# A change to a kernel

A Trainium2 kernel in raw Bass. Each change is traced through the code before it is run; then its result is given, and at the end why.

## The inputs

From the reference program:

~~~python
kernel_name = 'mk_seq_preln_d1_jaxref_r4_85541d'
_drawn_inputs = setup_inputs
def setup_inputs(seed: int=0):
    np.random.seed(seed)
    _w = jnp.asarray
    def _L0_attn_setup():
        import jax, jax.numpy as jnp
        import numpy as np
        B, T, D, H = (64, 128, 256, 256)
        key = jax.random.key(seed)
        k1, k2, k3 = jax.random.split(key, 3)
        scale = 0.02
        return {'x': jax.random.normal(k1, (B, T, D), dtype=jnp.float32), 'Wi': jax.random.normal(k2, (H, D), dtype=jnp.float32) * scale, 'bi': jnp.zeros((H,), dtype=jnp.float32), 'Wh': jax.random.normal(k3, (H, H), dtype=jnp.float32) * scale, 'bh': jnp.zeros((H,), dtype=jnp.float32)}
    _L0_attn_in = _L0_attn_setup()
    def _L0_ffn_setup():
        import jax, jax.numpy as jnp
        import numpy as np
        B, T, D = (4, 512, 256)
        H, DH, E, SEL = (8, 64, 5, 2)
        def _topk_mask(logits, k):
            _, idx = jax.lax.top_k(logits, k)
            return jnp.sum(jax.nn.one_hot(idx, logits.shape[-1], dtype=logits.dtype), axis=-2)
        key = jax.random.key(seed)
        ks = jax.random.split(key, 7)
        s = 0.02
        x = jax.random.normal(ks[0], (B, T, D), dtype=jnp.float32)
        Wq = jax.random.normal(ks[1], (D, H * DH), dtype=jnp.float32) * s
        Wk = jax.random.normal(ks[2], (D, H * DH), dtype=jnp.float32) * s
        Ws = jax.random.normal(ks[3], (D, H * E), dtype=jnp.float32) * s
        Wd = jax.random.normal(ks[4], (D, H * E), dtype=jnp.float32) * s
        Wv = jax.random.normal(ks[5], (E, D, DH), dtype=jnp.float32) * s
        Wo = jax.random.normal(ks[6], (E, DH, D), dtype=jnp.float32) * s
        return {'x': x, 'Wq': Wq, 'Wk': Wk, 'Ws': Ws, 'Wd': Wd, 'Wv': Wv, 'Wo': Wo}
    _L0_ffn_in = _L0_ffn_setup()
    _d = {'L0_attn_x': _L0_attn_in['x'], 'L0_attn_Wi': _L0_attn_in['Wi'], 'L0_attn_bi': _L0_attn_in['bi'], 'L0_attn_Wh': _L0_attn_in['Wh'], 'L0_attn_bh': _L0_attn_in['bh'], 'L0_ffn_Wq': _L0_ffn_in['Wq'], 'L0_ffn_Wk': _L0_ffn_in['Wk'], 'L0_ffn_Ws': _L0_ffn_in['Ws'], 'L0_ffn_Wd': _L0_ffn_in['Wd'], 'L0_ffn_Wv': _L0_ffn_in['Wv'], 'L0_ffn_Wo': _L0_ffn_in['Wo']}
    _x0 = _d['L0_attn_x']
    _d['L0_attn_x'] = jax.random.normal(jax.random.fold_in(jax.random.key(seed), 1), (2, 2048, 256), dtype=_x0.dtype)
    del _x0
    return _d
def setup_inputs(seed=0):
    import zlib
    import numpy as np
    out = dict(_drawn_inputs(seed))
    spreads = {'L0_attn_bi': (0.0, 0.1), 'L0_attn_bh': (0.0, 0.1)}
    factors = {'L0_ffn_Wq': 8.0,
     'L0_ffn_Wk': 8.0,
     'L0_ffn_Ws': 7.448,
     'L0_ffn_Wd': 5.795,
     'L0_ffn_Wv': 2.752,
     'L0_ffn_Wo': 2.773}
    for name, (base, spread) in spreads.items():
        noise = np.random.default_rng([zlib.crc32(name.encode()), seed]).standard_normal(out[name].shape)
        drawn = base * np.exp(spread * noise) if base else spread * noise
        out[name] = jnp.asarray(drawn.astype(out[name].dtype))
    for name, factor in factors.items():
        out[name] = (out[name] * factor).astype(out[name].dtype)
    return out
~~~

## The kernel

This version passes the check below. Parts that the changes do not touch are left out, as marked.

~~~python
from contextlib import ExitStack
import concourse.bass as bass
from concourse import mybir
F32 = mybir.dt.float32
F32R = mybir.dt.float32r
I32 = mybir.dt.int32
ALU = mybir.AluOpType
ACT = mybir.ActivationFunctionType
AX = mybir.AxisListType
P = 128
B, T, D = 2, 2048, 256
DC = D // P
H, DH, E, SEL = 8, 64, 5, 2
EPS = 1e-5
C = P // B
L = T // C
WARM = 16
TOLERANCE = 2.0 ** -21
JT = T // P
XV = E * DH
GL = 2 * H * E
PAIRS = H // 2
def build(nc, x, wi_t, wh_t, bi, bh, wq, wk, w_tok, wo, out):
    dram = {
        name: nc.dram_tensor(name, shape, F32, kind="Internal").ap()
# ... lines 26 to 31 left out
    with ExitStack() as ctx:
        ident = ctx.enter_context(nc.sbuf_tensor("ident", [P, P], F32))
        gates = ctx.enter_context(nc.sbuf_tensor("gates", [P, B * JT, 2 * H, E], F32))
        prepare(nc, dram, x, wi_t, wh_t, bi, bh, w_tok, ident, gates)
        attend(nc, dram, wq, wk, wo, ident, gates, out)
def rsqrt(v, link, y, var, tmp, tmp_bits, var_bits, y_bits):
    link(v.tensor_scalar(tmp_bits, var_bits, 1, None, ALU.logical_shift_right))
    link(v.tensor_scalar(y_bits, tmp_bits, -1.0, float(0x5F3759DF), ALU.mult, ALU.add))
    for _ in range(3):
        link(v.tensor_tensor(tmp, y, y, ALU.mult))
        link(v.tensor_tensor(tmp, tmp, var, ALU.mult))
        link(v.tensor_scalar(tmp, tmp, -0.5, 1.5, ALU.mult, ALU.add))
        link(v.tensor_tensor(y, y, tmp, ALU.mult))
def prepare(nc, dram, x, wi_t, wh_t, bi, bh, w_tok, ident, gates):
    with ExitStack() as ctx:
        def sb(name, shape, dt=F32):
            return ctx.enter_context(nc.sbuf_tensor(name, shape, dt))
        def psum(name):
            return ctx.enter_context(nc.psum_tensor(name, [P, 512], F32))
        def sem(name):
            return ctx.enter_context(nc.semaphore(name))
# ... lines 53 to 91 left out
        G = L // 4
        GROUPS = [2, 3, 0, 1]
        GJ = G // 2
        ROUTED = [(0, GJ), (GJ, 2 * GJ), (2 * GJ, 3 * GJ), (3 * GJ, JT - 1), (JT - 1, JT)]
        PARTS = [(0, G // 2), (G // 2, G), (G, 2 * G), (2 * G, 3 * G), (3 * G, L)]
        PAIR_ORDER = [j for g in GROUPS for j in range(g * G // 2, (g + 1) * G // 2)]
        count = [0]
        def logit_of(t):
            return logit[:, (t % B) * JT + t // B].rearrange("p g e -> p (g e)")
        def counted(ins):
            count[0] += 1
            ins.then_inc(dve, 1)
        def link(ins):
            counted(ins)
            nc.vector.wait_ge(dve, count[0])
# ... lines 107 to 119 left out
        with nc.Block() as block:
# ... lines 121 to 149 left out
            def _(pool):
                nc.gpsimd.memset(ident[:], 0.0).then_inc(ident_zero, 1)
                pool.wait_ge(ident_zero, 1)
                nc.gpsimd.affine_select(out=ident[:], in_=ident[:], compare_op=ALU.not_equal, fill=1.0,
                                        base=0, pattern=[[-1, P]], channel_multiplier=1).then_inc(ident_ok, 1)
                for e in range(E):
                    nc.gpsimd.memset(rank[:, :, :, e], float(e)).then_inc(ranks_zero, 1)
                for n, (lo, hi) in enumerate(PARTS):
                    pool.wait_ge(norm2_known, n + 1)
                    for s in range(lo, hi):
                        nc.gpsimd.tensor_scalar(xn[:, s, :], x_sb[:, s, :], mean[:, s:s + 1], rstd[:, s:s + 1],
                                                ALU.subtract, ALU.mult).then_inc(norm2, 1)
# ... lines 162 to 182 left out
                def start_states(steps):
                    dve_eng.wait_ge(h_ready, 2 * steps)
                    for k in range(DC):
                        last = v.tensor_copy(
                            h_t[:, k, 0, :].rearrange("p (b c) -> p b c", b=B)[:, :, 1:C],
                            h_t[:, k, L, :].rearrange("p (b c) -> p b c", b=B)[:, :, 0:C - 1])
                        last.then_inc(started, 1)
# ... lines 190 to 243 left out
                def transpose_pair(n, j, normed, done):
                    for s2 in range(2):
                        for k in range(DC):
                            last = nc.tensor.transpose(
                                normed[n % 2][:, (2 * k + s2) * P:(2 * k + s2 + 1) * P],
                                xn[:, 2 * j + s2, k * P:(k + 1) * P], ident[:])
                    last.then_inc(done, 1)
                def transposes1(lo, hi):
                    for n in range(lo, hi):
                        pe.wait_ge(norm1, 2 * n + 2)
                        if n >= 2 and n - 2 < 2 * GJ:
                            pe.wait_ge(tp1_act, n - 1)
                        elif n >= 2 and n % 2 == 0:
                            pe.wait_ge(tp1_act, 2 * GJ + (n - 2 * GJ) // 2)
                        elif n >= 2:
                            pe.wait_ge(tp1_dve, (n - 2 * GJ) // 2)
                        transpose_pair(n, PAIR_ORDER[n], tp, tp1)
                def x_part(q, s, alone=False):
                    for m in range(DC):
                        for k in range(DC):
                            last = nc.tensor.matmul(z[q % 2][m][:, 0:P], wi_sb[:, k, m * P:(m + 1) * P],
                                                    xn_t[:, k, s, :], start=(k == 0),
                                                    stop=alone and k == DC - 1)
                        if alone:
                            last.then_inc(z_ready, 1)
                def h_part(parity, steps, slot):
                    for k in range(DC):
                        pe.wait_ge(h_ready, steps * 2 - 1 + k)
                        for m in range(DC):
                            last = nc.tensor.matmul(z[parity][m][:, 0:P], wh_sb[:, k, m * P:(m + 1) * P],
                                                    h_t[:, k, slot, :], start=False, stop=(k == DC - 1))
                            if k == DC - 1:
                                last.then_inc(z_ready, 1)
                def sweep(steps):
                    with pe.Fori(0, L // 2 - 1) as i:
                        h_part(0, i * 2 + steps, i * 2)
                        x_part(1, i * 2 + 1)
                        h_part(1, i * 2 + (steps + 1), i * 2 + 1)
                        x_part(0, i * 2 + 2)
                    h_part(0, steps + (L - 2), L - 2)
                    x_part(1, L - 1)
                    h_part(1, steps + (L - 1), L - 1)
# ... lines 286 to 321 left out
                def back_to_rows(s):
                    if s >= 2:
                        pe.wait_ge(added, s - 1)
                    for k in range(DC):
                        last = nc.tensor.transpose(tp[s % 2][:, k * P:(k + 1) * P], h_t[:, k, s + 1, :],
                                                   ident[:])
                    last.then_inc(back, 1)
                def token_products(j):
                    pe.wait_ge(tp2_out, 2 * (j + 1))
                    for b in range(B):
                        t = 2 * j + b
                        if t >= 4:
                            pe.wait_ge(tok_out, 3 * (t - 3))
                        for k in range(DC):
                            last = nc.tensor.matmul(z[j % 2][b][:, 0:XV + GL], x2_t[:, k, b, j * P:(j + 1) * P],
                                                    w_tok_sb[:, k, :], start=(k == 0), stop=(k == DC - 1))
                        last.then_inc(tok, 1)
# ... lines 339 to 353 left out
            def _(act):
                def transposed1(n):
                    act.wait_ge(tp1, n + 1)
                    nc.scalar.activation(xn_t[:, :, 2 * PAIR_ORDER[n]:2 * PAIR_ORDER[n] + 2, :],
                                         tp[n % 2][:].rearrange("p (k s n) -> p k s n", k=DC, s=2),
                                         ACT.Copy).then_inc(tp1_act, 1)
# ... lines 360 to 362 left out
                def step(parity, steps, slot):
                    for m in range(DC):
                        act.wait_ge(z_ready, steps * 2 + m + 1)
                        nc.scalar.activation(h_t[:, m, slot, :], z[parity][m][:, 0:P], ACT.Tanh,
                                             bias=bias[:, m:m + 1]).then_inc(h_ready, 1)
# ... lines 368 to 388 left out
                for j in range(JT + 1):
                    if j < JT:
                        act.wait_ge(tp2, j + 1)
                        for k in range(DC):
                            nc.scalar.activation(
                                x2_t[:, k, :, j * P:(j + 1) * P].rearrange("p b (s c) -> p b s c", s=2),
                                tk[j % 2][:, 2 * k * P:2 * (k + 1) * P].rearrange("p (s b c) -> p b s c", s=2, b=B),
                                ACT.Copy).then_inc(tp2_out, 1)
                    for b in range(B if j else 0):
                        t = 2 * (j - 1) + b
                        products = z[(j - 1) % 2][b]
                        act.wait_ge(tok, t + 1)
                        nc.scalar.activation(weight[:, b * JT + j - 1, :], products[:, XV:XV + H * E], ACT.Exp,
                                             scale=-1.0).then_inc(tok_out, 1)
                        nc.scalar.activation(logit_of(t), products[:, XV:XV + GL], ACT.Copy).then_inc(tok_out, 1)
                        if t >= 2:
                            act.wait_ge(xv_stored[t % 2], 16 * (t // 2))
                        nc.scalar.activation(tok_sb[:, t % 2, :], products[:, 0:XV], ACT.Copy
                                             ).then_inc(tok_out, 1)
SCALE = DH ** -0.5
CH = 512
NCH = T // CH
ROWS = 2 * JT
UNITS = JT // 2
PBUF = 3
LAG_T = 2
LAG_AV = 6
AV_STEPS = JT // 4
HEAD = LAG_AV
FIRST_SLOTS = range(0, HEAD)
OWN_SLOTS = range(HEAD, ROWS)
NEXT_SLOTS = range(ROWS, ROWS + HEAD)
DVE_UNITS = 3
QUERY_SLOT = {9: 0, 17: 1, 25: 2}
LAST_U = UNITS - 2
TURN = [("k", 0), ("e", 0), ("k", 1), ("e", 1), ("k", 2), ("k", 3),
        ("t", ROWS - 2, 0), ("av", 2, 0), ("t", ROWS - 2, 1), ("t", ROWS - 2, 2), ("av", 2, 1), ("t", ROWS - 2, 3),
        ("t", ROWS - 1, 0), ("av", 3, 0), ("t", ROWS - 1, 1), ("t", ROWS - 1, 2), ("av", 3, 1), ("t", ROWS - 1, 3),
        ("q", 3)]
AHEAD_OF_ALL = [*(("k", n) for n in range(NCH)), *(("q", n) for n in range(NCH))]
def transposes_in(slot):
    return None if slot < LAG_T or slot in (ROWS, ROWS + 1) else slot - LAG_T
def product_in(slot):
    if slot < HEAD or slot >= ROWS + 4:
        return None, None
    return (UNITS - 1, slot - ROWS) if slot >= ROWS else ((slot - HEAD) // 4, (slot - HEAD) % 4)
def output_in(slot):
    n = slot - LAG_AV - 4
    if slot == ROWS:
        return UNITS - 2
    if slot == ROWS + 4:
        return UNITS - 1
    return n // 4 if 0 <= n and slot < ROWS and n % 4 == 0 else None
def copier(t, g):
    two = t in (ROWS - 2, ROWS - 1) or product_in(t + LAG_T)[0] is None
    return "dve" if g == 1 or (g == 3 and two) else "act"
def buffer_of(r):
    return r % ROWS % PBUF
def former_row(r):
    return max(q for q in range(r) if buffer_of(q) == buffer_of(r))
class Ring:
    def __init__(self, slots, turn, before=None):
        self.use, self.act, self.dve = {}, {}, {}
        self.before = before.totals() if before else (0, 0, 0)
        for slot in slots:
# ... lines 454 to 467 left out
        self.key = {n: key for key, n in self.use.items()}
    def add(self, key, act, dve):
        self.use[key] = len(self.use)
        if act:
            self.act[key] = len(self.act)
        if dve:
            self.dve[key] = len(self.dve)
    def totals(self):
        return len(self.use), len(self.act), len(self.dve)
def attend(nc, dram, wq, wk, wo, ident, gates, out):
    AHEAD = Ring(FIRST_SLOTS, AHEAD_OF_ALL)
    BODY = Ring([*OWN_SLOTS, *NEXT_SLOTS], TURN, before=AHEAD)
    A_USE, A_ACT, A_DVE = AHEAD.totals()
    N_USE, N_ACT, N_DVE = BODY.totals()
    assert A_USE % 2 == 0 and N_USE % 2 == 0
    with ExitStack() as ctx:
        def sb(name, shape, dt=F32):
            return ctx.enter_context(nc.sbuf_tensor(name, shape, dt))
        def psum(name, n):
            return ctx.enter_context(nc.psum_tensor(name, [P, n], F32))
        def sem(name):
            return ctx.enter_context(nc.semaphore(name))
# ... lines 490 to 505 left out
        o_t = sb("o_t", [P, 2, 2 * P])
# ... lines 507 to 510 left out
        ring = [psum(f"ring{p}", CH) for p in range(2)]
        av = [psum(f"av{p}", CH) for p in range(2)]
# ... lines 513 to 516 left out
        used, act_out, dve_out = sem("used"), sem("act_out"), sem("dve_out")
        keys, keys_upper, keys_lower = sem("keys"), sem("keys_upper"), sem("keys_lower")
        k_in, q_in = [sem(f"k_in{c}") for c in range(NCH // 2)], [sem(f"q_in{c}") for c in range(NCH)]
        scored, s_out, exp_out = sem("scored"), sem("s_out"), sem("exp_out")
        av_done, av_out = sem("av_done"), sem("av_out")
# ... lines 522 to 526 left out
        def experts_first(n):
            flat = probs[:].rearrange("p a n -> p (a n)")
            return flat[:, 2 * n * XV:2 * (n + 1) * XV].rearrange("p (j e k) -> p j e k", j=2, e=E)
        x1_in, projected, finished, out_in = sem("x1_in"), sem("projected"), sem("finished"), sem("out_in")
        def weigh(e, n, link, experts, to, scratch):
            for h in range(2):
                g_w = gate_v[:, 2 * n:2 * n + 2, h, :].unsqueeze(3).to_broadcast([P, 2, E, DH])
                link(e.tensor_tensor(scratch, experts, g_w, ALU.mult))
                out_h = to[:, 2 * n:2 * n + 2, h, :]
                for k in range(1, E):
                    left = scratch[:, :, 0, :] if k == 1 else out_h
                    ins = e.tensor_tensor(out_h, left, scratch[:, :, k, :], ALU.add)
                    if h == 0 or k < E - 1:
                        link(ins)
            return ins
        def keys_bank(n):
            return s_ps[n // 2][:, (n % 2) * CH:(n % 2 + 1) * CH]
        class Counts:
            def __init__(self, eng, ring_no, b=None, hp=None):
                self.eng, self.ring, self.b = eng, ring_no, b
                self.p = None if b is None else b * PAIRS + hp
            def wait(self, semaphore, n, per_pair, per_seq=0, before=0):
                v = n + before
                if self.p is not None:
                    v = self.p * per_pair + v
                    if per_seq:
                        v = v + self.b * per_seq
                self.eng.wait_ge(semaphore, v)
            def of_turn(self, semaphore, n, each):
                self.wait(semaphore, n, each, 0, 0 if self.p is None else each)
            def used(self, key):
                self.wait(used, self.ring.use[key] + 1, N_USE, JT, self.ring.before[0])
            def act_copied(self, key):
                self.wait(act_out, self.ring.act[key] + 1, N_ACT, JT, self.ring.before[1])
            def dve_copied(self, key):
                self.wait(dve_out, self.ring.dve[key] + 1, N_DVE, 0, self.ring.before[2])
            def copied(self, key):
                if key in self.ring.dve:
                    self.dve_copied(key)
                else:
                    self.act_copied(key)
            def row_copied(self, t):
                self.act_copied(("t", t, 2 if copier(t, 3) == "dve" else 3))
                self.dve_copied(("t", t, 3 if copier(t, 3) == "dve" else 1))
        with nc.Block() as block:
            @block.sync
            def _(sp):
                def load_weights(head_pair):
                    for n, w in enumerate((wk, wq)):
                        sp.dma_start(w_pair[:, :, n, :],
                                     w.rearrange("(k p) n -> p k n", p=P)[:, :, bass.ds(head_pair * P, P)]
                                     ).then_inc(w_in, 16)
                def load_chunk(seq, c):
                    sp.dma_start(xc[:, c], dram["x2t_dram"][:, :, bass.ds(seq, 1), c * CH:(c + 1) * CH]
                                 .rearrange("p k o n -> p k (o n)")).then_inc(x_in[c], 16)
                def load_values(seq, n):
                    sp.dma_start(xv_c[:, n % 2],
                                 dram["xv_dram"][bass.ds(seq, 1), 2 * n:2 * n + 2]
                                 .rearrange("o j p (e k) -> p (o j) e k", e=E)).then_inc(xv_in[n % 2], 16)
                top, bottom = slice(0, DH), slice(DH, P)
                OTHER_HALVES = ((0, bottom, top), (1, top, bottom))
                def lower_queries(c, n):
                    c.dve_copied(("q", n))
                    cs = slice(n * CH, (n + 1) * CH)
                    for h, to, of in OTHER_HALVES:
                        sp.dma_start(q_s[to, h, cs].bitcast(F32), q_low[of, n % 2, :].bitcast(F32)
                                     ).then_inc(q_in[n], 16)
                def twice_keys(c, n):
                    c.of_turn(keys_lower, 2 * n + 2, NCH)
                    cs = slice(2 * n * CH, 2 * (n + 1) * CH)
                    for h, to, of in OTHER_HALVES:
                        sp.dma_start(k_s[to, :, h, cs].bitcast(F32), k_s[of, :, h, cs].bitcast(F32)
                                     ).then_inc(k_in[n], 16)
                load_weights(0)
                load_chunk(0, 0)
                for n in (0, DVE_UNITS, 1, 2, *range(DVE_UNITS + 1, UNITS)):
                    if n == 1:
                        load_chunk(0, 1)
                    sp.dma_start(experts_first(n), dram["xv_dram"][0, 2 * n:2 * n + 2]
                                 .rearrange("j p (e k) -> p j e k", e=E)).then_inc(xv_first[n], 16)
                for c in range(2, NCH):
                    load_chunk(0, c)
                sp.dma_start(wo_sb[:, 0:2, :], wo[0:2 * P].rearrange("(c p) d -> p c d", p=P)).then_inc(wo_in, 16)
                sp.dma_start(wo_sb[0:DH, 2, :], wo[2 * P:XV]).then_inc(wo_in, 16)
                c = Counts(sp, AHEAD)
                for n in range(NCH // 2):
                    twice_keys(c, n)
                for n in range(NCH):
                    lower_queries(c, n)
                with sp.Fori(0, B) as b:
                    with sp.Fori(0, PAIRS) as hp:
# ... lines 618 to 620 left out
                        for n in range(UNITS):
                            if n >= 2:
                                c.wait(v_mixed, n - 1, UNITS)
                            load_values(seq, n)
                            if n == 1:
                                load_weights(pair)
                                sp.wait_ge(out_in, b * (32 * JT) + 16)
                                for chunk in range(NCH):
                                    load_chunk(seq, chunk)
                            if n in (4, 6, 7):
                                lower_queries(c, {4: 0, 6: 1, 7: 2}[n])
                        for n in range(NCH // 2):
                            twice_keys(c, n)
                        lower_queries(c, NCH - 1)
                        c.wait(v_mixed, UNITS, UNITS)
                        c.wait(av_done, UNITS, UNITS)
                        sp.dma_start(v_sb[:], v_next[:]).then_inc(v_in, 16)
                    for n in range(2):
                        sp.dma_start(last[:, 8 * n:8 * n + 8, :],
                                     dram["x1_dram"][bass.ds(b, 1), n * T // 2:(n + 1) * T // 2]
                                     .rearrange("o (j p) d -> p (o j) d", p=P)).then_inc(x1_in, 16)
                    rows = out.rearrange("b (c s) d -> b s c d", s=L)[bass.ds(b, 1)]
                    for j in range(JT):
                        sp.wait_ge(finished, b * JT + (j + 1))
                        for s2 in range(2):
                            sp.dma_start(rows[0, 2 * j + s2], last[s2 * C:(s2 + 1) * C, j, :]).then_inc(out_in, 16)
                sp.wait_ge(out_in, 16 + 32 * JT * B)
            @block.gpsimd
            def _(pool):
                g = nc.gpsimd
                def mix(u, link):
                    for i in range(2):
                        j = 2 * u + i
                        link(g.tensor_tensor(mixed[:], o_rows[:, u % 2, i].unsqueeze(2).to_broadcast([P, 2, E, DH]),
                                             gate_o[:, j].unsqueeze(3).to_broadcast([P, 2, E, DH]), ALU.mult))
                        link(g.tensor_tensor(acc[:, j], acc[:, j], mixed[:, 0], ALU.add))
                        ins = g.tensor_tensor(acc[:, j], acc[:, j], mixed[:, 1], ALU.add)
                        if i == 0:
                            link(ins)
                    ins.then_inc(gated, 1)
                total = [0]
                def link0(ins):
                    total[0] += 1
                    ins.then_inc(pool_chain, 1)
                    pool.wait_ge(pool_chain, total[0])
# ... lines 666 to 678 left out
                LINKS = 2 + 9 * UNITS + 5 * UNITS
# ... lines 680 to 685 left out
                        def link(ins):
                            done[0] += 1
                            ins.then_inc(pool_chain, 1)
                            c.wait(pool_chain, done[0], LINKS, 0, before)
# ... lines 690 to 708 left out
            def _(eng):
                v = nc.vector
                def lower_keys(c, n):
                    c.of_turn(keys_upper, n + 1, NCH)
                    cs = slice(n * CH, (n + 1) * CH)
                    for h in range(2):
                        ps = slice(h * DH, (h + 1) * DH)
                        ins = v.tensor_tensor(k_s[ps, 1, h, cs], keys_bank(n)[ps, :], k_s[ps, 0, h, cs].bitcast(F32),
                                              ALU.subtract)
                    ins.then_inc(keys_lower, 1)
                def lower_queries(c, n):
                    c.act_copied(("q", n))
                    if n >= 2:
                        c.of_turn(q_in[n - 2], 32, 32)
                    elif c.p is not None:
                        c.of_turn(q_in[n - 2 + NCH], 0, 32)
                    cs = slice(n * CH, (n + 1) * CH)
                    for h in range(2):
                        ps = slice(h * DH, (h + 1) * DH)
                        ins = v.tensor_tensor(q_low[ps, n % 2, :], ring[c.ring.use["q", n] % 2][ps, :],
                                              q_s[ps, h, cs].bitcast(F32), ALU.subtract)
                    ins.then_inc(dve_out, 1)
                def scores_out(c, r, c2):
                    c.wait(scored, 2 * r + c2 + 1, 2 * ROWS)
                    if c2 == 0 and r >= PBUF and ("t", former_row(r), 3) in c.ring.use:
                        c.used(("t", former_row(r), 3))
                    if c2 == 1:
                        c.wait(s_out, 2 * r + 1, 2 * ROWS)
                    v.tensor_scalar(probs[:, buffer_of(r), c2 * T // 2:(c2 + 1) * T // 2], s_ps[c2][:],
                                    -SCALE, least[:, r % ROWS, 0:1] if c2 else None, ALU.mult, ALU.min,
                                    accum_out=least[:, r % ROWS, c2:c2 + 1]).then_inc(s_out, 1)
                def transposed_out(c, t, g):
                    c.used(("t", t, g))
                    u = t // 4
                    if u >= 2:
                        c.wait(av_done, u - 1, UNITS)
                    v.tensor_copy(probs_t[:, u % 2, 4 * g:4 * g + 4, t % 2, (t // 2 % 2) * P:(t // 2 % 2 + 1) * P],
                                  ring[c.ring.use["t", t, g] % 2][:].rearrange("p (j n) -> p j n", n=P)
                                  ).then_inc(dve_out, 1)
                def rows_out(c, u):
                    c.wait(exp_out, 4 * u + 4, ROWS)
                    v.tensor_tensor(inv[:], sums[:, 4 * u:4 * u + 4, 0], sums[:, 4 * u:4 * u + 4, 1],
                                    ALU.add).then_inc(dve, 1)
                    c.wait(dve, 2 * u + 1, 2 * UNITS)
                    v.reciprocal(inv[:], inv[:]).then_inc(dve, 1)
                    c.wait(dve, 2 * u + 2, 2 * UNITS)
                    c.used(("o", u))
                    c.wait(gated, u - 1, UNITS, 0, 2)
                    v.tensor_tensor(o_rows[:, u % 2].rearrange("p i h d -> p (i h) d"),
                                    ring[c.ring.use["o", u] % 2][:, 0:2 * P].rearrange("p (n d) -> p n d", d=DH),
                                    inv[:].unsqueeze(2).to_broadcast([P, 4, DH]), ALU.mult
                                    ).then_inc(dve_out, 1)
                def turn(c):
                    for op in TURN:
                        if op[0] == "k":
                            lower_keys(c, op[1])
                        elif op[0] == "q":
                            lower_queries(c, op[1])
                        elif op[0] == "t" and copier(*op[1:]) == "dve":
                            transposed_out(c, *op[1:])
                def one_slot(c, slot):
                    t = transposes_in(slot)
                    scores_out(c, slot, 0)
                    if t is not None:
                        transposed_out(c, t, 1)
                    scores_out(c, slot, 1)
                    if t is not None and copier(t, 3) == "dve":
                        transposed_out(c, t, 3)
                    if slot in QUERY_SLOT:
                        lower_queries(c, QUERY_SLOT[slot])
                    if output_in(slot) is not None:
                        rows_out(c, output_in(slot))
                made = [0]
                def link_first(ins):
                    made[0] += 1
                    ins.then_inc(dve_first, 1)
                    eng.wait_ge(dve_first, made[0])
                scratch = probs_t[:].rearrange("p u j h n -> p (u j h n)")[:, 0:2 * XV].rearrange(
                    "p (j e k) -> p j e k", j=2, e=E)
                eng.wait_ge(first_gates, 1)
                c = Counts(eng, AHEAD)
                for i, (what, n) in enumerate(AHEAD_OF_ALL):
                    if i % 2 == 1 and i // 2 < DVE_UNITS:
                        eng.wait_ge(xv_first[i // 2], 16)
                        weigh(v, i // 2, link_first, experts_first(i // 2), v_sb, scratch
                              ).then_inc(first_mixed_dve, 1)
                        eng.wait_ge(first_mixed_dve, i // 2 + 1)
                        if i // 2 == DVE_UNITS - 1:
                            eng.sem_inc(v_in, 8)
# ... lines 798 to 801 left out
                for slot in FIRST_SLOTS:
                    if slot < PBUF:
                        last_unit = min(UNITS - 1, ((slot + 1) * T - 1) // (2 * XV))
                        eng.wait_ge(first_mixed, last_unit + 1 - DVE_UNITS)
                    one_slot(c, slot)
                with eng.Fori(0, B) as b:
                    eng.wait_ge(used, b * (PAIRS * N_USE + JT) + A_USE)
                    v.memset(acc[:], 0.0).then_inc(acc_zero, 1)
                    with eng.Fori(0, PAIRS) as hp:
                        c = Counts(eng, BODY, b, hp)
                        for slot in OWN_SLOTS:
                            one_slot(c, slot)
                        turn(c)
                        for slot in NEXT_SLOTS:
                            one_slot(c, slot)
                    eng.wait_ge(x1_in, b * 32 + 32)
                    for j in range(JT):
                        eng.wait_ge(projected, b * JT + (j + 1))
                        v.tensor_tensor(last[:, j, :], av[j % 2][:, 0:D], last[:, j, :], ALU.add
                                        ).then_inc(finished, 1)
            @block.tensor
            def _(pe):
                mm = nc.tensor.matmul
                def project(c, n, is_query, bank):
                    c.of_turn(w_in, 32, 32)
                    c.of_turn(x_in[n], 16, 16)
                    for k in range(DC):
                        ins = mm(bank, w_pair[:, k, is_query, :], xc[:, n, k, :], start=(k == 0),
                                 stop=(k == DC - 1))
                    return ins
                def queries(c, n):
                    bank = bank_of(c, ("q", n))
                    project(c, n, 1, bank[:]).then_inc(used, 1)
                def project_keys(c, n):
                    if c.p is not None:
                        c.wait(s_out, 2 * (ROWS - 1) + n // 2 + 1, 2 * ROWS)
                    project(c, n, 0, keys_bank(n)).then_inc(keys, 1)
                def bank_of(c, key):
                    n = c.ring.use[key]
                    if n >= 2:
                        c.copied(c.ring.key[n - 2])
                    elif c.p is None:
                        pass
                    elif n == 0:
                        c.wait(act_out, 0, N_ACT, JT, A_ACT)
                        c.wait(dve_out, -1, N_DVE, 0, A_DVE)
                    else:
                        c.wait(dve_out, 0, N_DVE, 0, A_DVE)
                    return ring[n % 2]
                def scores(c, r, c2):
                    h, i = r % 2, r % ROWS // 2
                    pairs = 1 + r // ROWS
                    if r % 8 == 0 and c2 == 0:
                        c.wait(q_in[r % ROWS // 8], 32 * pairs, 32)
                    if r >= 1:
                        c.wait(s_out, 2 * (r - 1) + c2 + 1, 2 * ROWS)
# ... lines 858 to 865 left out
                def transposes(c, t, g):
                    to = bank_of(c, ("t", t, g))
                    c.wait(exp_out, t + 1, ROWS)
                    for n in range(4):
                        ins = nc.tensor.transpose(to[:, n * P:(n + 1) * P],
                                                  probs[:, buffer_of(t), (4 * g + n) * P:(4 * g + n + 1) * P],
                                                  ident[:])
                    ins.then_inc(used, 1)
                def product(c, u, part, half):
                    if part == 0 and half == 0:
                        if u == 0:
                            c.wait(act_out, 0, N_ACT, JT, A_ACT)
                            c.wait(dve_out, 0, N_DVE, 0, A_DVE)
                            c.wait(v_in, 16, 16)
                        else:
                            c.row_copied(4 * u + 3)
                        if u >= 2:
                            c.wait(av_out, u - 1, UNITS)
                    for j in range(part * AV_STEPS + half * 2, part * AV_STEPS + half * 2 + 2):
                        for h in range(2):
                            ins = mm(av[u % 2][h * DH:(h + 1) * DH, 0:2 * P], v_sb[:, j, h, :],
                                     probs_t[:, u % 2, j, h, :], start=(j == 0), stop=(j == JT - 1))
                    if part == 3 and half == 1:
                        ins.then_inc(av_done, 1)
                def output(c, u):
                    bank = bank_of(c, ("o", u))
                    c.wait(av_out, u + 1, UNITS)
                    for i in range(2):
                        ins = nc.tensor.transpose(bank[:, i * P:(i + 1) * P],
                                                  o_t[:, u % 2, i * P:(i + 1) * P], ident[:])
                    ins.then_inc(used, 1)
                def turn(c):
                    for op in TURN:
                        if op[0] == "k":
                            project_keys(c, op[1])
                        elif op[0] == "q":
                            queries(c, op[1])
                        elif op[0] == "t":
                            transposes(c, *op[1:])
                        elif op[0] == "av":
                            product(c, LAST_U, *op[1:])
                def one_slot(c, slot):
                    t = transposes_in(slot)
                    u, part = product_in(slot)
                    scores(c, slot, 0)
                    if t is not None:
                        transposes(c, t, 0)
                    if u is not None:
                        product(c, u, part, 0)
                    if t is not None:
                        transposes(c, t, 1)
                    scores(c, slot, 1)
                    if t is not None:
                        transposes(c, t, 2)
                    if u is not None:
                        product(c, u, part, 1)
                    if t is not None:
                        transposes(c, t, 3)
                    if slot in QUERY_SLOT:
                        queries(c, QUERY_SLOT[slot])
                    if output_in(slot) is not None:
                        output(c, output_in(slot))
# ... lines 928 to 934 left out
                    one_slot(c, slot)
                with pe.Fori(0, B) as b:
                    with pe.Fori(0, PAIRS) as hp:
                        c = Counts(pe, BODY, b, hp)
                        for slot in OWN_SLOTS:
                            one_slot(c, slot)
                        turn(c)
                        for slot in NEXT_SLOTS:
                            one_slot(c, slot)
                    pe.wait_ge(wo_in, 32)
                    pe.wait_ge(dve_out, b * (PAIRS * N_DVE) + (PAIRS * N_DVE + A_DVE))
                    pe.wait_ge(act_out, b * (PAIRS * N_ACT + JT) + (PAIRS * N_ACT + A_ACT))
                    for j in range(JT + 1):
                        if j < JT:
                            pe.wait_ge(gated, b * (PAIRS * UNITS) + ((PAIRS - 1) * UNITS + 2 + j // 2 + 1))
                            if j >= 2:
                                pe.wait_ge(act_out, b * (PAIRS * N_ACT + JT) + (PAIRS * N_ACT + A_ACT + j - 1))
                            a = acc[:, j].rearrange("p e d -> p (e d)")
                            for k in range(3):
                                w = P if k < 2 else DH
                                ins = nc.tensor.transpose(ring[j % 2][0:w, k * P:(k + 1) * P],
                                                          a[:, k * P:k * P + w], ident[:])
                            ins.then_inc(used, 1)
                        if j >= 1:
                            i = j - 1
                            pe.wait_ge(act_out, b * (PAIRS * N_ACT + JT) + (PAIRS * N_ACT + A_ACT + i + 1))
                            if i >= 2:
                                pe.wait_ge(finished, b * JT + (i - 1))
# ... lines 963 to 969 left out
            def _(act):
                a = nc.scalar.activation
                def upper_parts(to, n, src):
                    for h in range(2):
                        ps = slice(h * DH, (h + 1) * DH)
                        ins = a(to[ps, h, n * CH:(n + 1) * CH], src[ps, :], ACT.Copy)
                    return ins
                def upper_keys(c, n):
                    c.of_turn(keys, n + 1, NCH)
                    upper_parts(k_s[:, 0], n, keys_bank(n)).then_inc(keys_upper, 1)
                def upper_queries(c, n):
                    c.used(("q", n))
                    upper_parts(q_s, n, ring[c.ring.use["q", n] % 2]).then_inc(act_out, 1)
                def exponentials(c, r, half):
                    if half == 0:
                        c.wait(s_out, 2 * r + 2, 2 * ROWS)
                    x = probs[:, buffer_of(r), half * T // 2:(half + 1) * T // 2]
                    ins = a(x, x, ACT.Exp, bias=least[:, r % ROWS, 1:2], scale=-1.0,
                            accum_out=sums[:, r % ROWS, half:half + 1])
                    if half:
                        ins.then_inc(exp_out, 1)
                def transposed_out(c, t, g):
                    c.used(("t", t, g))
                    u = t // 4
                    if u >= 2:
                        c.wait(av_done, u - 1, UNITS)
                    a(probs_t[:, u % 2, 4 * g:4 * g + 4, t % 2, (t // 2 % 2) * P:(t // 2 % 2 + 1) * P],
                      ring[c.ring.use["t", t, g] % 2][:].rearrange("p (j n) -> p j n", n=P), ACT.Copy
                      ).then_inc(act_out, 1)
                def turn(c):
                    for op in TURN:
                        if op[0] == "e":
                            exponentials(c, ROWS - 1, op[1])
                        elif op[0] == "k":
                            upper_keys(c, op[1])
                        elif op[0] == "q":
                            upper_queries(c, op[1])
                        elif op[0] == "t" and copier(*op[1:]) == "act":
                            transposed_out(c, *op[1:])
                def one_slot(c, slot):
                    r, t = slot - 1, transposes_in(slot)
                    new_row = slot not in (0, ROWS)
                    if new_row:
                        exponentials(c, r, 0)
                    if t is not None:
                        transposed_out(c, t, 0)
                    if new_row:
                        exponentials(c, r, 1)
                    if output_in(slot) is not None:
                        u = output_in(slot)
                        c.wait(av_done, u + 1, UNITS)
                        if u >= 2:
                            c.used(("o", u - 2))
                        a(o_t[:, u % 2, :], av[u % 2][:, 0:2 * P], ACT.Copy).then_inc(av_out, 1)
                    if t is not None:
                        transposed_out(c, t, 2)
                        if copier(t, 3) == "act":
                            transposed_out(c, t, 3)
                    if slot in QUERY_SLOT:
                        upper_queries(c, QUERY_SLOT[slot])
# ... lines 1030 to 1036 left out
                    one_slot(c, slot)
                with act.Fori(0, B) as b:
                    with act.Fori(0, PAIRS) as hp:
                        c = Counts(act, BODY, b, hp)
                        for slot in OWN_SLOTS:
                            one_slot(c, slot)
                        turn(c)
                        for slot in NEXT_SLOTS:
                            one_slot(c, slot)
                    for n in (NCH - 2, NCH - 1):
                        act.wait_ge(q_in[n], b * (32 * PAIRS) + 32 * (PAIRS + 1))
                    for j in range(JT):
                        act.wait_ge(used, b * (PAIRS * N_USE + JT) + (PAIRS * N_USE + A_USE + j + 1))
                        if j >= 2:
                            act.wait_ge(projected, b * JT + (j - 1))
                        a(acc_t[:, j % 2, 0:2, :], ring[j % 2][:, 0:2 * P].rearrange("p (c n) -> p c n", c=2), ACT.Copy)
                        a(acc_t[0:DH, j % 2, 2, :], ring[j % 2][0:DH, 2 * P:3 * P], ACT.Copy).then_inc(act_out, 1)
_INS = ["x", "wi_t", "wh_t", "bi", "bh", "wq", "wk", "w_tok", "wo"]
def kernel(L0_attn_x, L0_attn_Wi, L0_attn_bi, L0_attn_Wh, L0_attn_bh, L0_ffn_Wq, L0_ffn_Wk, L0_ffn_Ws,
# ... lines 1056 to 1073 left out
    args = [nc.dram_tensor(k, arrays[k].shape, mybir.dt.from_np(arrays[k].dtype), kind="ExternalInput").ap()
            for k in _INS]
    out = nc.dram_tensor("out", [B, T, D], F32, kind="ExternalOutput").ap()
# ... lines 1077 to 1080 left out
~~~

## The check

Each version is built for the chip and then run in the instruction-level simulator with its race detector on. The run must end, and the outputs must be finite and agree with the reference within bounds. A version can fail by a data race, a semaphore race, a deadlock, NaN or inf, wrong values, a read of memory that it has not written, or a refusal by the build. The simulator fills memory that was never written with NaN and refuses most reads of bytes that still belong to an earlier tile. The race detector takes semaphore waits and drains, with what follows from them, as order. Queue order serves between TensorE's matmuls and transposes, except in the row-tile case below; on another engine it does not order a compute instruction's write after an earlier compute instruction's read, whatever the distance. It also counts as data races, when nothing orders them, two engines on one PSUM bank and 32-partition quadrant, reads included; two matmuls from different row tiles of one tiling mode into one bank and quadrant; and two Pool instructions in which different Q7 cores both read or both write the same 16 partitions, the cores being counted from each operand's start partition. A wait on an engine's compute instruction covers its earlier compute instructions. Most reads of SBUF or PSUM bytes last written under another tensor's name are refused, padding included.

## Change 1, to the kernel above

~~~diff
--- before.py
+++ after.py
@@ -418,13 +418,15 @@
 FIRST_SLOTS = range(0, HEAD)
 OWN_SLOTS = range(HEAD, ROWS)
 NEXT_SLOTS = range(ROWS, ROWS + HEAD)
-DVE_UNITS = 3
+DVE_UNITS = 4
 QUERY_SLOT = {9: 0, 17: 1, 25: 2}
 LAST_U = UNITS - 2
 TURN = [("k", 0), ("e", 0), ("k", 1), ("e", 1), ("k", 2), ("k", 3),
         ("t", ROWS - 2, 0), ("av", 2, 0), ("t", ROWS - 2, 1), ("t", ROWS - 2, 2), ("av", 2, 1), ("t", ROWS - 2, 3),
         ("t", ROWS - 1, 0), ("av", 3, 0), ("t", ROWS - 1, 1), ("t", ROWS - 1, 2), ("av", 3, 1), ("t", ROWS - 1, 3),
         ("q", 3)]
+LAST_TURN = [op for op in TURN if op[0] not in ("k", "q")]
+NO_QUERIES, NO_ROWS = [("q", 3)], [[("t", ROWS + n, g) for n in rows for g in range(4)] for rows in ((0, 1, 2), (3,))]
 AHEAD_OF_ALL = [*(("k", n) for n in range(NCH)), *(("q", n) for n in range(NCH))]
 def transposes_in(slot):
     return None if slot < LAG_T or slot in (ROWS, ROWS + 1) else slot - LAG_T
@@ -554,6 +556,15 @@
                 self.eng.wait_ge(semaphore, v)
             def of_turn(self, semaphore, n, each):
                 self.wait(semaphore, n, each, 0, 0 if self.p is None else each)
+            def goes_on(self):
+                return self.p < B * PAIRS - 1
+            def ends(self):
+                return self.p == B * PAIRS - 1
+            def passed(self, semaphore, keys):
+                numbers = {id(used): self.ring.use, id(act_out): self.ring.act, id(dve_out): self.ring.dve}
+                n = len([k for k in keys if k in numbers[id(semaphore)]])
+                if n:
+                    self.eng.drain().then_inc(semaphore, n)
             def used(self, key):
                 self.wait(used, self.ring.use[key] + 1, N_USE, JT, self.ring.before[0])
             def act_copied(self, key):
@@ -599,13 +610,12 @@
                                      ).then_inc(k_in[n], 16)
                 load_weights(0)
                 load_chunk(0, 0)
-                for n in (0, DVE_UNITS, 1, 2, *range(DVE_UNITS + 1, UNITS)):
-                    if n == 1:
-                        load_chunk(0, 1)
+                for i, n in enumerate((0, DVE_UNITS, *range(1, DVE_UNITS), *range(DVE_UNITS + 1, UNITS))):
+                    if i in (1, 2):
+                        load_chunk(0, i)
                     sp.dma_start(experts_first(n), dram["xv_dram"][0, 2 * n:2 * n + 2]
                                  .rearrange("j p (e k) -> p j e k", e=E)).then_inc(xv_first[n], 16)
-                for c in range(2, NCH):
-                    load_chunk(0, c)
+                load_chunk(0, NCH - 1)
                 sp.dma_start(wo_sb[:, 0:2, :], wo[0:2 * P].rearrange("(c p) d -> p c d", p=P)).then_inc(wo_in, 16)
                 sp.dma_start(wo_sb[0:DH, 2, :], wo[2 * P:XV]).then_inc(wo_in, 16)
                 c = Counts(sp, AHEAD)
@@ -629,9 +639,10 @@
                                     load_chunk(seq, chunk)
                             if n in (4, 6, 7):
                                 lower_queries(c, {4: 0, 6: 1, 7: 2}[n])
-                        for n in range(NCH // 2):
-                            twice_keys(c, n)
-                        lower_queries(c, NCH - 1)
+                        with sp.If(c.goes_on()):
+                            for n in range(NCH // 2):
+                                twice_keys(c, n)
+                            lower_queries(c, NCH - 1)
                         c.wait(v_mixed, UNITS, UNITS)
                         c.wait(av_done, UNITS, UNITS)
                         sp.dma_start(v_sb[:], v_next[:]).then_inc(v_in, 16)
@@ -758,8 +769,8 @@
                                     ring[c.ring.use["o", u] % 2][:, 0:2 * P].rearrange("p (n d) -> p n d", d=DH),
                                     inv[:].unsqueeze(2).to_broadcast([P, 4, DH]), ALU.mult
                                     ).then_inc(dve_out, 1)
-                def turn(c):
-                    for op in TURN:
+                def turn(c, ops):
+                    for op in ops:
                         if op[0] == "k":
                             lower_keys(c, op[1])
                         elif op[0] == "q":
@@ -811,9 +822,17 @@
                         c = Counts(eng, BODY, b, hp)
                         for slot in OWN_SLOTS:
                             one_slot(c, slot)
-                        turn(c)
-                        for slot in NEXT_SLOTS:
-                            one_slot(c, slot)
+                        with eng.If(c.goes_on()):
+                            turn(c, TURN)
+                            for slot in NEXT_SLOTS:
+                                one_slot(c, slot)
+                        with eng.If(c.ends()):
+                            turn(c, LAST_TURN)
+                            c.passed(dve_out, NO_QUERIES)
+                            rows_out(c, UNITS - 2)
+                            c.passed(dve_out, NO_ROWS[0])
+                            rows_out(c, UNITS - 1)
+                            c.passed(dve_out, NO_ROWS[1])
                     eng.wait_ge(x1_in, b * 32 + 32)
                     for j in range(JT):
                         eng.wait_ge(projected, b * JT + (j + 1))
@@ -894,8 +913,8 @@
                         ins = nc.tensor.transpose(bank[:, i * P:(i + 1) * P],
                                                   o_t[:, u % 2, i * P:(i + 1) * P], ident[:])
                     ins.then_inc(used, 1)
-                def turn(c):
-                    for op in TURN:
+                def turn(c, ops):
+                    for op in ops:
                         if op[0] == "k":
                             project_keys(c, op[1])
                         elif op[0] == "q":
@@ -938,9 +957,22 @@
                         c = Counts(pe, BODY, b, hp)
                         for slot in OWN_SLOTS:
                             one_slot(c, slot)
-                        turn(c)
-                        for slot in NEXT_SLOTS:
-                            one_slot(c, slot)
+                        with pe.If(c.goes_on()):
+                            turn(c, TURN)
+                            for slot in NEXT_SLOTS:
+                                one_slot(c, slot)
+                        with pe.If(c.ends()):
+                            turn(c, LAST_TURN)
+                            c.passed(used, NO_QUERIES)
+                            product(c, UNITS - 1, 0, 0)
+                            output(c, UNITS - 2)
+                            for part in range(4):
+                                for half in range(2):
+                                    if (part, half) != (0, 0):
+                                        product(c, UNITS - 1, part, half)
+                            c.passed(used, NO_ROWS[0])
+                            output(c, UNITS - 1)
+                            c.passed(used, NO_ROWS[1])
                     pe.wait_ge(wo_in, 32)
                     pe.wait_ge(dve_out, b * (PAIRS * N_DVE) + (PAIRS * N_DVE + A_DVE))
                     pe.wait_ge(act_out, b * (PAIRS * N_ACT + JT) + (PAIRS * N_ACT + A_ACT))
@@ -996,8 +1028,13 @@
                     a(probs_t[:, u % 2, 4 * g:4 * g + 4, t % 2, (t // 2 % 2) * P:(t // 2 % 2 + 1) * P],
                       ring[c.ring.use["t", t, g] % 2][:].rearrange("p (j n) -> p j n", n=P), ACT.Copy
                       ).then_inc(act_out, 1)
-                def turn(c):
-                    for op in TURN:
+                def output_out(c, u):
+                    c.wait(av_done, u + 1, UNITS)
+                    if u >= 2:
+                        c.used(("o", u - 2))
+                    a(o_t[:, u % 2, :], av[u % 2][:, 0:2 * P], ACT.Copy).then_inc(av_out, 1)
+                def turn(c, ops):
+                    for op in ops:
                         if op[0] == "e":
                             exponentials(c, ROWS - 1, op[1])
                         elif op[0] == "k":
@@ -1016,11 +1053,7 @@
                     if new_row:
                         exponentials(c, r, 1)
                     if output_in(slot) is not None:
-                        u = output_in(slot)
-                        c.wait(av_done, u + 1, UNITS)
-                        if u >= 2:
-                            c.used(("o", u - 2))
-                        a(o_t[:, u % 2, :], av[u % 2][:, 0:2 * P], ACT.Copy).then_inc(av_out, 1)
+                        output_out(c, output_in(slot))
                     if t is not None:
                         transposed_out(c, t, 2)
                         if copier(t, 3) == "act":
@@ -1040,11 +1073,19 @@
                         c = Counts(act, BODY, b, hp)
                         for slot in OWN_SLOTS:
                             one_slot(c, slot)
-                        turn(c)
-                        for slot in NEXT_SLOTS:
-                            one_slot(c, slot)
+                        with act.If(c.goes_on()):
+                            turn(c, TURN)
+                            for slot in NEXT_SLOTS:
+                                one_slot(c, slot)
+                        with act.If(c.ends()):
+                            turn(c, LAST_TURN)
+                            c.passed(act_out, NO_QUERIES)
+                            output_out(c, UNITS - 2)
+                            c.passed(act_out, NO_ROWS[0])
+                            output_out(c, UNITS - 1)
+                            c.passed(act_out, NO_ROWS[1])
                     for n in (NCH - 2, NCH - 1):
-                        act.wait_ge(q_in[n], b * (32 * PAIRS) + 32 * (PAIRS + 1))
+                        act.wait_ge(q_in[n], b * (32 * PAIRS - (32 if n == NCH - 1 else 0)) + 32 * (PAIRS + 1))
                     for j in range(JT):
                         act.wait_ge(used, b * (PAIRS * N_USE + JT) + (PAIRS * N_USE + A_USE + j + 1))
                         if j >= 2:
~~~

### Trace

1. Hunks in order.
- `DVE_UNITS` 3 to 4; new `LAST_TURN`, `NO_QUERIES`, `NO_ROWS`.
- `Counts`: `goes_on`, `ends`, and `passed` (drain plus increment of `used`, `act_out` or `dve_out`).
- SP head: order of the `xv_first` and `x_in` loads.
- SP loop: `twice_keys` and `lower_queries(3)` only when p < 7.
- DVE, PE, ACT: `turn(c, ops)`; in trip p = 7 a short tail replaces the turn and `NEXT_SLOTS`.
- ACT: `output_out` factored out; the wait on `q_in[3]` changes.

2. Head loads. The tuple is (0, 4, 1, 2, 3, 5, 6, 7), all eight units once. Chunk 1 goes before unit 4, chunk 2 before unit 1, chunk 3 last, chunk 0 earlier. Each chunk has its own `x_in[c]`, so the new order changes no count.

3. Can DVE overwrite experts in `probs` that Pool still reads? A unit is 640 elements and a row buffer is 2048. Slot 0: last_unit = 2047 // 640 = 3, wait value 0. Units 0 to 3 are now DVE's own, each closed by `eng.wait_ge(first_mixed_dve, i // 2 + 1)`. Unit 4 starts at 2560, beyond buffer 0. Slot 1: 4095 // 640 = 6, wait 3. Slot 2: unit 7, wait 4. Odd i up to 7 exists in the eight entries of `AHEAD_OF_ALL`, so `i // 2 == 3` is reached and `sem_inc(v_in, 8)` runs once. Pool's share is partly left out and not judged.

4. Ring counts in p = 7. Let o6 have use index n. q3 is n-1, rows 32 to 34 take n+1 to n+12, o7 is n+13, row 35 takes n+14 to n+17. `passed(used, NO_QUERIES)` adds 1 before o6, `NO_ROWS[0]` adds 12 before o7, `NO_ROWS[1]` adds 4. This matches the order of slots 32 to 37, given that the left-out `Ring.__init__` follows `one_slot`. ACT and DVE filter the same keys through their own dictionaries, so N_ACT and N_DVE are reached too.

5. Are the ring banks free? o6 waits on key n-2, ("t", 31, 3), copied by DVE. o7 lies in the other bank and waits on n+11, ("t", 34, 2), an ACT key that the ACT drain supplies. That bank was last really used by ("t", 31, 2), which ACT copied before the drain. The final `pe.wait_ge(dve_out, ...)` is met only after DVE's drain behind `rows_out(7)`. The banks hold.

6. Does the tail stall? PE `product(7,0,0)` waits for row 31 and `av_out` of u = 5. PE `output(6)` waits `av_out` 7; ACT gives it after `av_done` 7, which ("av", 3, 1) in `LAST_TURN` raises. The rest of product 7 gives `av_done` 8, ACT copies it, and `output(7)` follows. `rows_out(7)` needs `exp_out` 32, reached with row 31 in the turn. ACT's `NO_ROWS[0]` increment comes before its wait on `av_done` 8. No cycle.

7. `q_in[3]`: the head gives 32 and seven trips give 224, total 256. The wait at b = 1 is (128 - 32) + 160 = 256; at b = 0 it is 160 = 32 + 4*32. `q_in[2]`: 288 against 128 + 160 = 288. Both exact.

8. Waits leaving with SP's removed block in p = 7: `keys_lower`, and `dve_copied(("q", 3))`. Which transfers did they cover? In the same trip, at n == 1, SP still runs `for chunk in range(NCH): load_chunk(seq, chunk)`, writing `xc[:, 0]` to `xc[:, 3]` on `x_in[0..3]`. The waits on `x_in` are in `project`: `c.of_turn(x_in[n], 16, 16)`. In p = 7, `QUERY_SLOT` projects queries 0, 1, 2, so chunks 0, 1, 2 are awaited, and SP learns of it through its own `lower_queries` at n = 4, 6, 7. Chunk 3 was awaited only by the turn's ("k", 3) and ("q", 3). `LAST_TURN` drops both. No printed line now waits for the last increment of `x_in[3]`.

9. Does anything touch those bytes afterwards? After the pairs SP loads `last[:, 8 * n:8 * n + 8, :]` from `x1_dram`. The definitions of `xc` and `last` are left out. The printed evidence: the chunk load is guarded by `sp.wait_ge(out_in, b * (32 * JT) + 16)`, and `out_in` counts the stores that read `last`. A chunk load needs that guard only if it overwrites `last`. Sizes agree: `xc` is 4*2*512*4 = 16384 bytes per partition, `last` is 16*256*4 = 16384. `last` is then a view of `xc`, and its second half covers chunks 2 and 3.

10. Is there another order between chunk 3's write and the second `last` load? SP's remaining waits are `v_mixed`, `av_done` and `out_in`; `av_done` comes from products that no longer depend on chunk 3. `lower_queries(2)` covers `x_in[2]`. Both transfers start from SP, but the Trainium skill's DMA page says two DMAs on one engine or queue are not ordered, and that only the completion semaphore orders them. Formerly the chain was `x_in[3]`, PE, ACT, DVE `dve_out` for q3, SP. The write-after-write pair is open; so are DVE's add into `last` and the output stores against the late chunk write.

11. Trip p = 3 (b = 0) is clean: `goes_on` holds, the full turn runs and the old chain stands. The weights load in p = 7 is awaited in `project` by `c.of_turn(w_in, 32, 32)` for queries 0, 1, 2, and after the pairs no printed line touches `w_pair`. The last `v_sb` load still waits `av_done`.

12. Weighing. Counts, banks and progress of the short tail close. The fault found is the prefetched chunk 3 of the last trip, whose completion nobody awaits before the residual rows load into the same bytes. It exists on every schedule for a detector that takes only waits as order, though values would probably be right. The one uncertainty is the left-out aliasing, strongly implied by the `out_in` guard. The forecast is a data race between two DMA writes.

Verdict before the run: it fails with a data race (chance of passing: 27 in 100).

### Result

The version passed the check.

## Why change 1 passed

A near version failed with a semaphore race:

~~~text
SemaphoreRace: PE (I-7925) increments semaphore 138:used from 1137 to 1138 and is not ordered after Activation (I-9261)'s wait for it >= 1136, which can be met by PE (I-7912) (incremented it to 1136) and also by this update: on hardware the wait may pass after either.
~~~

From that version to this one:

~~~diff
--- before.py
+++ after.py
@@ -419,5 +419,5 @@
 OWN_SLOTS = range(HEAD, ROWS)
 NEXT_SLOTS = range(ROWS, ROWS + HEAD)
-DVE_UNITS = 3
+DVE_UNITS = 4
 QUERY_SLOT = {9: 0, 17: 1, 25: 2}
 LAST_U = UNITS - 2
@@ -563,5 +563,7 @@
             def passed(self, semaphore, keys):
                 numbers = {id(used): self.ring.use, id(act_out): self.ring.act, id(dve_out): self.ring.dve}
-                self.eng.sem_inc(semaphore, len([k for k in keys if k in numbers[id(semaphore)]]))
+                n = len([k for k in keys if k in numbers[id(semaphore)]])
+                if n:
+                    self.eng.drain().then_inc(semaphore, n)
             def used(self, key):
                 self.wait(used, self.ring.use[key] + 1, N_USE, JT, self.ring.before[0])
@@ -609,11 +611,10 @@
                 load_weights(0)
                 load_chunk(0, 0)
-                for n in (0, DVE_UNITS, 1, 2, *range(DVE_UNITS + 1, UNITS)):
-                    if n == 1:
-                        load_chunk(0, 1)
+                for i, n in enumerate((0, DVE_UNITS, *range(1, DVE_UNITS), *range(DVE_UNITS + 1, UNITS))):
+                    if i in (1, 2):
+                        load_chunk(0, i)
                     sp.dma_start(experts_first(n), dram["xv_dram"][0, 2 * n:2 * n + 2]
                                  .rearrange("j p (e k) -> p j e k", e=E)).then_inc(xv_first[n], 16)
-                for c in range(2, NCH):
-                    load_chunk(0, c)
+                load_chunk(0, NCH - 1)
                 sp.dma_start(wo_sb[:, 0:2, :], wo[0:2 * P].rearrange("(c p) d -> p c d", p=P)).then_inc(wo_in, 16)
                 sp.dma_start(wo_sb[0:DH, 2, :], wo[2 * P:XV]).then_inc(wo_in, 16)
~~~

The easiest place to break is the count catch-up in `passed`. By recount, `used` stands at 1016 when trip p = 7 starts, 1129 after `OWN_SLOTS`, and 1137 after the eight transposes of `LAST_TURN`. `NO_QUERIES` then adds 1, giving 1138, exactly the update of PE (I-7925). The wait for 1136 belongs to `c.used(("t", t, g))` for ("t", 31, 2), whose transpose group PE (I-7912) ends.

The near version used `self.eng.sem_inc(...)`. The Trainium skill's PSUM page says that the sequencer waits only for earlier instructions to be dispatched, so such an increment can fire while a transpose is in flight. Activation's wait could then pass before its bank was written; the message says that the wait may pass after either update.

`self.eng.drain().then_inc(semaphore, n)` closes this: the same page says that a drain waits for the engine to go idle. The deciding rule is from that page and the message. With the drain, `used` continues 1138, 1139 (o6), 1151, 1152 (o7), 1156, which is the value that ACT's and PE's closing phases are built on: 20 + 8*140 + 16.

On a chip. No chip run of this version is shown, and a pass in the simulator leaves that open.

The trace in hindsight. Steps 10 and 12 went wrong. Step 8 correctly finds that no printed line waits for the last `x_in[3]`. Step 9 then says "`last` is then a view of `xc`", an inference from equal 16384-byte sizes and the `out_in` guard, never a printed definition. Step 10 calls the pair open, and step 12 says it "exists on every schedule". The run reports no such race. Whether the bytes are separate or something orders them is not settled by print; the printed lines supported a suspicion, not a dominant finding. Nothing shows the named fault in this version.

The deciding place was visited only as arithmetic. Step 4 counts the additions and step 5 mentions "the ACT drain", but no step asks what `drain().then_inc` guarantees against earlier transposes. Setting `used` at 1137 beside Activation's wait for 1136 would have shown both the risk and its closure. The counts in steps 4, 5 and 7 hold.

To carry over. When a shortened tail makes up skipped semaphore counts, check that each make-up increment sits on a drain or an engine instruction, or is otherwise ordered after the wait or after the increments that the wait counts, so that it cannot meet a wait meant for work still in flight. Do not let an alias inferred only from sizes and a guard decide the forecast.
